# A change to a kernel

A Trainium2 kernel in raw Bass for eight cores. Each change is traced through the code before it is run; then its result is given, and at the end why.

## The kernel

This version passes the check below. Parts that the changes do not touch are left out, as marked.

~~~python
from contextlib import ExitStack
import concourse.bass as bass
from concourse import mybir
F32, F16, BF16 = mybir.dt.float32, mybir.dt.float16, mybir.dt.bfloat16
ALU, ACT, AX = mybir.AluOpType, mybir.ActivationFunctionType, mybir.AxisListType
B, S, HID, NH, D, FF = 4, 1024, 256, 16, 128, 1024
CORES = 8
PARTS = CORES // B
P = 128
RATIO, TOPK = 4, 8
HALF = D // 4
ROT = 2 * HALF
KC = HID // P
NT = S // P
OWN = S // PARTS
QT = OWN // P
KVR = OWN + P
KT = KVR // P
KV0 = S - KVR
C = S // RATIO
CT = P // RATIO
CPAD = C - QT * CT
FC = FF // P
W = 512
TILES = NH * QT
K0, Q, K1, V0, V1 = range(5)
KSPLIT, VSPLIT = KVR // 2, 3 * P
PIECE = {K0: (1, 0, KSPLIT), Q: (0, P, OWN), K1: (1, KSPLIT, KVR - KSPLIT),
         V0: (2, 0, VSPLIT), V1: (2, VSPLIT, KVR - VSPLIT)}
# ... lines 30 to 36 stand in the diff
FWHT_SCALE = float(FF) ** -0.5
EXP = ACT.Exp
LOG_EXP = "natural_log_exp_and_others"
def layout(parts):
# ... lines 41 to 45 left out
SM, SM_COLS = layout((("wk", KC * D), ("wv", KC * D), ("bv", 2 * D), ("bo", HID), ("wcmp", HID), ("bias", NH * 4),
                      ("bk", 1), ("bk_turned", 1), ("bcmp", 1), ("qw", 1), ("kw", 1)))
CS, CS_COLS = layout((("ident", P), ("group", CT), ("had", P)))
BF, BF_COLS = layout((("ident", P), ("mask_l", 2 * 2 * P), ("mask_s", QT * C)))
TAB = KVR + C
# ... lines 51 to 57 left out
START, LAST = -1, TILES + LAG_PV + 1
# ... lines 59 to 63 left out
HW = OWN // HALVES
HT = HW // P
GROUP = ((0, 4), (4, 8), (8, 12), (12, 14), (14, 16))
def timetable():
    jobs = {m: [] for m in range(START - 1, LAST)}
# ... lines 69 to 72 left out
        jobs[m].sort(key=lambda j: (j[0] not in SUMMED, j[0] not in (V0, V1), j[1], j[0]))
    jobs[START - 1] = [(i, 0) for i in (K0, K1, Q, SK0, SK1, SQ)] + [(K0, 1), (Q, 1), (SK0, 1), (V0, 0)]
    for kind, steps in STEPS.items():
# ... lines 76 to 82 left out
BUTTERFLY_STEPS = (5, 8, 11, 14, 17, 19)
# ... lines 84 to 89 left out
def program(nc, x, xown, wqkv, wo, w1t, w3t, w2t, small, consts, spread, tables, masks, out):
    ctx = ExitStack()
    with ctx:
        def sb(name, shape, dt):
            return ctx.enter_context(nc.sbuf_tensor(name, shape, dt))
        def bank(name):
            return ctx.enter_context(nc.psum_tensor(name, [P, W], F32))
        def sem(name):
            return ctx.enter_context(nc.semaphore(name))
# ... lines 99 to 102 left out
        stg = [sb("stage0", [P, KC * FF], F32), sb("stage1", [P, KC * FF], F32)]
        xio = stg[0][:, 0:QT * HID].rearrange("p (t h) -> p t h", t=QT)
# ... lines 105 to 118 left out
        def ctx_of(u, cols):
            return by_heads[u // (NH // 2)][:, u % (NH // 2), cols]
        first, _ = layout((("x", NT * HID), ("cos", TAB), ("sin", TAB)))
# ... lines 122 to 124 left out
        xnh, xnl = sb("xnh", [P, KC, KVR], F16), sb("xnl", [P, KC, KVR], F16)
        WST = 3
        wst_ = sb("wst", [P, WST * 3 * KC * D], F32)
        wst = wst_[:, :].rearrange("p (u a k d) -> p u a k d", u=WST, a=3, k=KC)
        wch, wcl = sb("wch", [P, 2, 3, KC, D], F16), sb("wcl", [P, 2, 3, KC, D], F16)
        bvh = sb("bvh", [P, NH], F32)
# ... lines 131 to 137 stand in the diff
        sq = scratch[:, 3 * PROJ_COLS:4 * PROJ_COLS]
        rk = sb("rk", [P, 2, KSPLIT], F32)
        RB = 3
        rq, nrq = sb("rq", [P, RB, QT], F32), sb("nrq", [P, RB, QT], F32)
# ... lines 142 to 148 stand in the diff
        c_spread = scrap("spread", CT)
        c_lw = scrap("lw", CT).rearrange("p (r t) -> p r t", r=RATIO)
        c_gm, c_gs, c_gr = scrap("gm", CT), scrap("gs", CT), scrap("gr", CT)
        c_bd = scrap("bd").rearrange("p (t c) -> p t c", t=NT)
# ... lines 153 to 170 stand in the diff
        def cst(name, rows=slice(0, P)):
            a, b = CS[name]
            return cs[rows, a:b]
        ident = cst("ident")
        wk = par("wk").rearrange("p (k d) -> p k d", k=KC)
        wv = par("wv").rearrange("p (k d) -> p k d", k=KC)
        bias = par("bias")
        def head_bias(u, i, rows=slice(0, P)):
            return bias[rows, u * 4 + i:u * 4 + i + 1]
        J = [bank("proj0"), bank("proj1"), bank("proj2")]
# ... lines 181 to 186 stand in the diff
        x_in = [sem("x_in0"), sem("x_in1"), sem("x_in2")]
        w_in = [sem("w_in%d" % i) for i in range(WST)]
        w2_in, wo_in, xr_in, o_out = sem("w2_in"), sem("wo_in"), sem("xr_in"), sem("o_out")
        stage_in = [sem("stage_in%d" % i) for i in range(2)]
        set_done, cos_ready, tabk_ready, tabq_ready = (
            sem("set_done"), sem("cos_ready"), sem("tabk_ready"), sem("tabq_ready"))
        had_step, had_done = sem("had_step"), sem("had_done")
        stage_hi, stage_lo, bv_done = sem("stage_hi"), sem("stage_lo"), sem("bv_done")
        ln_stats, ln_aggr, ln_log, ln_rstd, xn_rows = (
            sem("ln_stats"), sem("ln_aggr"), sem("ln_log"), sem("ln_rstd"), sem("xn_rows"))
        xt_done, xth_done, xtl_done = sem("xt_done"), sem("xth_done"), sem("xtl_done")
        lg_done, lt_done, c_step, lw_sub, lw_exp, lw_done, wt_done, bd_done, ent_done, ent_copied = (
            sem("lg_done"), sem("lt_done"), sem("c_step"), sem("lw_sub"), sem("lw_exp"), sem("lw_done"),
            sem("wt_done"), sem("bd_done"), sem("ent_done"), sem("ent_copied"))
        ck_done, cv_done, ck_sq, ck_ss, ck_log, ck_rstd, ck_step, comp_done = (
            sem("ck_done"), sem("cv_done"), sem("ck_sq"), sem("ck_ss"), sem("ck_log"), sem("ck_rstd"),
            sem("ck_step"), sem("comp_done"))
        wqk_hi, wqk_lo, wv_hi, wv_lo = sem("wqk_hi"), sem("wqk_lo"), sem("wv_hi"), sem("wv_lo")
        proj_done, proj_used, square_done, v_done = (
            sem("proj_done"), sem("proj_used"), sem("square_done"), sem("v_done"))
        k_log, q_log, krstd_done, q_rstd, qrstd_done = (
            sem("k_log"), sem("q_log"), sem("krstd_done"), sem("q_rstd"),
            sem("qrstd_done"))
        sum_done, k_norm, lo_done = sem("sum_done"), sem("k_norm"), sem("lo_done")
        hi_done = {K0: sem("k0_hi_done"), Q: sem("q_hi_done"), K1: sem("k1_hi_done")}
# ... lines 212 to 224 stand in the diff
            return CPAD + CT * (t + 1)
        def split_tile(m):
            return divmod(m, QT)
        def low_place(u, i):
            return u * ROPED + ((K0, Q, K1) if u else (K0, K1, Q)).index(i)
        def k_place(u, i):
            return u * 2 + (K0, K1).index(i)
        ROWS = ((KV0 // P, KV0 // P + 4), (KV0 // P + 4, NT), (0, KV0 // P))
        GROUPS = ((3, 4, 5, 6), (7,), (0, 1, 2))
        STAGED = ((w1t, w1h, w1l, 0), (w3t, w3h, w3l, 1))
        SCH = KC * FF // W
        PREP = {m: n * SCH + i for n, steps in enumerate(PREP_STEPS) for i, m in enumerate(steps)}
        def staged_parts(n):
            _, h, l, buf = STAGED[n // SCH]
            cols = slice(n % SCH * W, (n % SCH + 1) * W)
            flat = "p a b -> p (a b)"
            return h[:, :, :].rearrange(flat)[:, cols], l[:, :, :].rearrange(flat)[:, cols], \
                stg[buf][:, n % SCH * W:(n % SCH + 1) * W]
        CONTEXT_AFTER = {u * QT + QT - 1: u for u in range(NH - 1)} | {(NH - 1) * QT + t: NH - 1 + t for t in range(QT)}
# ... lines 244 to 249 stand in the diff
        block = ctx.enter_context(nc.Block())
        @block.sync
        def _(sp):
            def load_rows(n):
                a, b = ROWS[n]
                sp.dma_start(xrow[:, a:b, :],
                             x[a * P:b * P, :].rearrange("(t p) h -> p t h", p=P)).then_inc(x_in[n], 16)
            def load_head(u):
                if u >= WST:
                    sp.wait_ge(wqk_lo, u - WST + 1)
                    sp.wait_ge(wv_lo, u - WST + 1)
                sp.dma_start(wst[:, u % WST, :, :, :].rearrange("p a k d -> p (a k d)"),
                             wqkv[u * P:u * P + P, :]).then_inc(w_in[u % WST], 16)
            def load_staged(n):
                src, _, _, buf = STAGED[n]
                sp.dma_start(stg[buf][:, :], src).then_inc(stage_in[n], 16)
            load_rows(0)
            sp.dma_start(cs[:, :], consts).then_inc(consts_in, 16)
            load_rows(1)
            load_rows(2)
            load_head(0)
            sp.dma_start(sml[:, :], small).then_inc(small_in, 16)
            sp.dma_start(cos_in[0:ROT, :], tables[0:ROT, :]).then_inc(tables_in, 16)
            sp.dma_start(sin_in[:, :], tables[ROT:2 * ROT, :]).then_inc(tables_in, 16)
            load_staged(0)
            load_head(1)
            sp.dma_start(c_spread, spread).then_inc(spread_in, 16)
# ... lines 277 to 291 stand in the diff
            sp.wait_ge(o_out, 16 * QT)
        @block.gpsimd
        def _(pool):
            def weights_low(u, v):
                pool.wait_ge(wv_hi if v else wqk_hi, u + 1)
                which = slice(2, 3) if v else slice(0, 2)
                flat = "p a k d -> p (a k d)"
                pool.tensor_tensor(wcl[:, u % 2, which, :, :].rearrange(flat),
                                   wst[:, u % WST, which, :, :].rearrange(flat),
                                   wch[:, u % 2, which, :, :].rearrange(flat),
                                   ALU.subtract).then_inc(wv_lo if v else wqk_lo, 1)
            def rope_sum(u, i):
                pool.wait_ge(proj_used, PIECES[i, u] + 1)
                pool.tensor_tensor(rot[0:ROT, u % 2, AT[i]], rot[0:ROT, u % 2, AT[i]], rot2[:, AT[i]],
                                   ALU.add).then_inc(sum_done, 1)
            def k_scale(u, i):
                pool.wait_ge(krstd_done, k_place(u, i) + 1)
                pool.wait_ge(sum_done, low_place(u, i) + 1)
                pool.tensor_tensor(rot[:, u % 2, AT[i]], rot[:, u % 2, AT[i]], rk[:, int(i == K1), :],
                                   ALU.mult).then_inc(k_norm, 1)
            def low(u, i):
                isk, a, n = PIECE[i]
                h, l = ((qh, ql), (kh, kl))[isk]
                cols = slice(a, a + n) if isk else slice(0, OWN)
# ... lines 316 to 327 stand in the diff
                pool.wait_ge(s_done, (len(GROUP) - 2) * QT + t + 1)
                pool.tensor_tensor(sums[:, t, :], sums[:, t, :], gate[:, t, :], ALU.mult).then_inc(z_done, 1)
                pool.wait_ge(z_done, t + 1)
                pool.tensor_tensor(xio[:, t, :], xio[:, t, :], sums[:, t, :], ALU.add).then_inc(base_done, 1)
            def staged_low(n):
                h, l, src = staged_parts(n)
                pool.wait_ge(stage_hi, n + 1)
                pool.tensor_tensor(l, src, h, ALU.subtract).then_inc(stage_lo, 1)
            def hadamard_stage(n, minus):
                src, dst = stg[n % 2], stg[1 - n % 2]
                r = (1 << n) * HID
                a = src[:, :].rearrange("p (g two r) -> p g two r", two=2, r=r)
                o = dst[:, :].rearrange("p (g two r) -> p g two r", two=2, r=r)
                if n:
                    pool.wait_ge(had_step, 2 * n)
                else:
                    pool.wait_ge(w2_in, 16)
                    pool.wait_ge(stage_lo, 2 * SCH)
                if minus:
                    pool.tensor_tensor(o[:, :, 1, :], a[:, :, 0, :], a[:, :, 1, :], ALU.subtract).then_inc(had_step, 1)
                else:
                    pool.tensor_tensor(o[:, :, 0, :], a[:, :, 0, :], a[:, :, 1, :], ALU.add).then_inc(had_step, 1)
# ... lines 350 to 359 left out
            pool.memset(eps_c[:, 0:1], LN_EPS)
            pool.memset(eps_c[:, 1:2], RMS_EPS)
            pool.memset(eps_c[:, 2:3], RMS_EPS * D).then_inc(set_done, 1)
            pool.memset(ones_f[:, :], 1.0).then_inc(set_done, 1)
# ... lines 364 to 370 stand in the diff
            pool.tensor_scalar(tabc[:, 0, :], cos_in[:, :], par("qw"), None, ALU.mult).then_inc(tabq_ready, 1)
            pool.tensor_scalar(tabs[0:ROT, :], sin_in[:, :], par("qw", slice(0, ROT)), None,
                               ALU.mult).then_inc(tabq_ready, 1)
            staged_low(0)
# ... lines 375 to 383 left out
            low(0, Q)
            weights_low(0, 1)
            rope_sum(1, K0)
            for n in range(2, SCH):
# ... lines 388 to 395 stand in the diff
                            do[task](u)
                if (n := PREP.get(m)) is not None:
                    staged_low(n)
                if m in BUTTERFLY_STEPS:
                    hadamard_stage(*divmod(BUTTERFLY_STEPS.index(m), 2))
                for kind, n in JOBS.get(m - 1, ()):
                    if kind == WOUT and n // QT == len(GROUP) - 2:
                        base(n % QT)
        @block.scalar
        def _(act):
            def weights_high(u, v):
                act.wait_ge(w_in[u % WST], 16 * (u // WST + 1))
                if u >= 2:
                    act.wait_ge(proj_done, PLACE[V1 if v else K1, u - 2] + 1)
                which = slice(2, 3) if v else slice(0, 2)
                flat = "p a k d -> p (a k d)"
                act.activation(wch[:, u % 2, which, :, :].rearrange(flat), wst[:, u % WST, which, :, :].rearrange(flat),
                               ACT.Copy).then_inc(wv_hi if v else wqk_hi, 1)
            def squares(u, i):
                act.wait_ge(proj_done, PLACE[i, u] + 1)
                isk, _, n = PIECE[i]
                act.activation(sq[:, AT[i]], bank_of(i, u)[:, 0:n], ACT.Square,
                               bias=head_bias(u, isk)).then_inc(square_done, 1)
# ... lines 419 to 426 stand in the diff
                act.wait_ge(proj_done, PLACE[kind, u] + 1)
                if n >= 2:
                    act.wait_ge(k_norm, n - 1)
                act.activation(to, bank_of(kind, u)[:, 0:KSPLIT], ACT.Ln, bias=eps_c[:, 1:2],
                               scale=1.0 / D).then_inc(k_log, 1)
                act.wait_ge(k_log, n + 1)
                act.activation(to, to, EXP, scale=-0.5).then_inc(krstd_done, 1)
            def q_factors(u):
                act.wait_ge(proj_done, PLACE[SQ, u] + 1)
                act.activation(nrq[:, u % RB, :], bank_of(SQ, u)[:, 0:QT], ACT.Ln,
                               bias=eps_c[:, 2:3]).then_inc(q_log, 1)
                act.wait_ge(q_log, u + 1)
                act.activation(rq[:, u % RB, :], nrq[:, u % RB, :], EXP, scale=-0.5).then_inc(q_rstd, 1)
            def q_negate(u):
                act.wait_ge(q_rstd, u + 1)
                act.activation(nrq[:, u % RB, :], rq[:, u % RB, :], ACT.Copy, scale=-1.0).then_inc(qrstd_done, 1)
            def exps(m):
# ... lines 444 to 459 stand in the diff
                act.activation(w2f[:, 2 * n:2 * n + 2, :].rearrange("p a b -> p (a b)"), bank_of(HAD, n)[:, :],
                               ACT.Copy).then_inc(had_done, 1)
            steps = [0]
            def logistic(to, of, scale, done):
                act.activation(to, of, EXP, scale=-scale).then_inc(logistic_step, 1)
                act.wait_ge(logistic_step, steps[0] + 1)
                act.activation(to, to, ACT.Ln, bias=ones_f[:, 0:1]).then_inc(logistic_step, 1)
                act.wait_ge(logistic_step, steps[0] + 2)
                act.activation(to, to, EXP, scale=-1.0).then_inc(done, 1)
                steps[0] += 2
            def hidden_gate(n):
# ... lines 471 to 474 left out
                logistic(f_th[:, n % 2, :], bank_of(FFU, n)[:, 0:HW], 1.0, th_done)
            def output_gate(t):
                place = PLACE[DOWN, t]
                act.wait_ge(proj_done, place + 1)
# ... lines 479 to 497 stand in the diff
                act.activation(h, src, ACT.Copy).then_inc(stage_hi, 1)
            def norm_factors(n):
                a, b = GROUPS[n][0], GROUPS[n][-1] + 1
                act.wait_ge(ln_aggr, sum(len(g) for g in GROUPS[:n + 1]))
                act.activation(lnr[:, a:b], lnm[:, a:b, 1], ACT.Ln, bias=eps_c[:, 0:1]).then_inc(ln_log, 1)
                act.wait_ge(ln_log, n + 1)
                act.activation(lnr[:, a:b], lnr[:, a:b], EXP, scale=-0.5).then_inc(ln_rstd, 1)
            def rows_high(n):
                g, k = divmod(n, KC)
                act.wait_ge(xt_done, n + 1)
                cols = slice(0, W) if g == 0 else slice(W, KVR)
                act.activation(xnh[:, k, cols], (SC, T)[g][k][:, 0:cols.stop - cols.start],
                               ACT.Copy).then_inc(xth_done, 1)
            def block_exp():
                act.wait_ge(lw_sub, 1)
                act.activation(c_lw[:, :, :], c_lw[:, :, :], EXP).then_inc(lw_exp, 1)
            def copy_entries():
                act.wait_ge(ent_done, 2)
                act.activation(c_ent[:, :, :].rearrange("p k c -> p (k c)"), T[1][:, :],
                               ACT.Copy).then_inc(ent_copied, 1)
# ... lines 518 to 538 left out
            act.activation(tabc[:, 1, :], cos_in[:, :], ACT.Copy, scale=par("kw")).then_inc(tabk_ready, 1)
            act.activation(tabs[ROT:2 * ROT, :], sin_in[:, :], ACT.Copy,
                           scale=par("kw", slice(0, ROT))).then_inc(tabk_ready, 1)
# ... lines 542 to 549 left out
            act.activation(bvh[:, :], bias[:, 2:NH * 4:4], ACT.Copy, scale=0.5).then_inc(bv_done, 1)
# ... lines 551 to 556 left out
            q_negate(0)
            squares(1, Q)
            compressed_norms()
            k_factors(1, K0)
# ... lines 561 to 568 stand in the diff
                    now = lambda task: m == step_of(task, u)
                    if now("weights qk high"):
                        weights_high(u, 0)
                    if now("factors K1"):
# ... lines 573 to 579 left out
                for kind, n in JOBS[m]:
                    if kind in (V0, V1):
                        v_rows(n, kind)
                    elif kind in (K0, Q, K1):
                        squares(n, kind)
                    elif kind not in (WOUT, *SUMMED):
                        {HAD: hadamard_rows, FFU: hidden_gate, DOWN: output_gate}[kind](n)
                if (n := CONTEXT_AFTER.get(m - LAG_PV)) is not None:
                    context(n)
                for u in range(NH):
                    if m == step_of("negated Q", u):
                        q_negate(u)
                if (n := PREP.get(m)) is not None:
                    staged_high(n)
# ... lines 594 to 601 stand in the diff
                isk, a, n = PIECE[i]
                if u == 0:
                    dve.wait_ge(tabk_ready if isk else tabq_ready, 2)
                dve.wait_ge(square_done, low_place(u, i) + 1)
# ... lines 606 to 609 left out
                bank_, pos = bank_of(i, u), slice(a, a + n)
                dve.scalar_tensor_tensor(rot[:, u % 2, AT[i]], bank_[:, 0:n], head_bias(u, isk), tabc[:, isk, pos],
                                         ALU.add, ALU.mult)
                for to, of in ((0, HALF), (HALF, 0)):
                    at = slice(isk * ROT + of, isk * ROT + of + HALF)
                    ins = dve.scalar_tensor_tensor(
                        rot2[to:to + HALF, AT[i]], bank_[of:of + HALF, 0:n], head_bias(u, 3 * isk, at),
                        tabs[at, pos], ALU.add, ALU.mult)
                ins.then_inc(proj_used, 1)
            def high(u, i):
                isk, a, n = PIECE[i]
                if isk:
                    dve.wait_ge(k_norm, k_place(u, i) + 1)
                else:
# ... lines 624 to 629 stand in the diff
                dve.wait_ge(scores_done, m + 1)
                if t == 0:
                    dve.wait_ge(qrstd_done, u + 1)
                by_itself(dve)
                dve.max(st[:, i, 0:TOPK], SC[i][:, 0:ns]).then_inc(top8_done, 1)
                dve.tensor_tensor_reduce(sloc[:, i, :], SC[i][:, C:W], mask_l[:, min(t, 1), :],
                                         1.0, -3.0e38, ALU.add, ALU.max, st[:, i, 8:9]).then_inc(locmax_done, 1)
            def mark(m):
                t, i = m % QT, m % 2
                ns = sparse_cols(t)
                dve.wait_ge(top8_done, m + 1)
                by_itself(dve)
                dve.match_replace(marked[:, i, 0:ns], st[:, i, 0:TOPK], SC[i][:, 0:ns], PICKED)
            def shift(m):
                (u, t), i = split_tile(m), m % 2
                dve.wait_ge(locmax_done, m + 1)
                dve.tensor_scalar(nm[:, i, :], st[:, i, 0:9:8], 0.1 * NEG, nrq[:, u % RB, t:t + 1], ALU.max,
                                  ALU.mult).then_inc(max_done, 1)
            def select(m):
# ... lines 649 to 655 stand in the diff
                dve.wait_ge(sum_sel, m + 1)
                dve.tensor_scalar(den[:, i, :], den[:, i, :], DEN_MIN, 2.0, ALU.max, ALU.mult).then_inc(den_done, 1)
            def factors(m):
                dve.wait_ge(den_done, m + 1)
                dve.reciprocal(rden[:, m % QT, :], den[:, m % 2, :]).then_inc(sel_done, 1)
# ... lines 661 to 668 left out
            def normalise_rows(n):
                dve.wait_ge(ln_rstd, n + 1)
                for t in GROUPS[n]:
                    dve.tensor_scalar(xrow[:, t, :], xrow[:, t, :], lnm[:, t, 0:1], lnr[:, t:t + 1], ALU.subtract,
                                      ALU.mult).then_inc(xn_rows, 1)
            def rows_low(n):
                g, k = divmod(n, KC)
                dve.wait_ge(xth_done, n + 1)
                cols = slice(0, W) if g == 0 else slice(W, KVR)
# ... lines 678 to 706 left out
            def block_diagonal():
                dve.wait_ge(wt_done, 1)
                dve.tensor_tensor(c_bd[:, :, :], X[:, WT].rearrange("p (t o) -> p t o", o=1).broadcast_to([P, NT, CT]),
                                  cst("group").rearrange("p (o c) -> p o c", o=1).broadcast_to([P, NT, CT]),
                                  ALU.mult).then_inc(bd_done, 1)
            ends = slice(KVR, TAB)
            two = "p a b -> p (a b)"
            def rotate_entries():
                dve.wait_ge(tabk_ready, 2)
                dve.wait_ge(ck_sq, 1)
                dve.scalar_tensor_tensor(c_t1[:, :], SC[0][:, 0:C], par("bk"), tabc[:, 1, ends], ALU.add,
                                         ALU.mult).then_inc(ck_step, 1)
                for to, of in ((0, HALF), (HALF, 0)):
                    at = slice(ROT + of, ROT + of + HALF)
                    ins = dve.scalar_tensor_tensor(c_t2[to:to + HALF, :], SC[0][of:of + HALF, 0:C], par("bk_turned", at),
                                                   tabs[at, ends], ALU.add, ALU.mult)
                ins.then_inc(ck_step, 1)
                dve.wait_ge(ck_step, 2)
                dve.tensor_tensor(c_t1[0:ROT, :], c_t1[0:ROT, :], c_t2[:, :], ALU.add).then_inc(ck_step, 1)
            def compressed_keys():
                dve.wait_ge(ck_rstd, 1)
                dve.wait_ge(ck_step, 3)
                dve.tensor_tensor(c_t1[:, :], c_t1[:, :], c_rk[:, :], ALU.mult).then_inc(ck_step, 1)
                dve.wait_ge(ck_step, 4)
                dve.tensor_copy(ckh[:, :], c_t1[:, :]).then_inc(ck_step, 1)
                dve.wait_ge(ck_step, 5)
# ... lines 733 to 740 stand in the diff
                if n:
                    dve.wait_ge(hid_done, n)
                dve.tensor_tensor(f_a[:, :], f_th[:, n % 2, :], bank_[:, 0:HW], ALU.mult).then_inc(gate_done, 1)
                dve.wait_ge(gate_done, n + 1)
                if n >= FC and n % FC == 0:
                    dve.wait_ge(proj_done, PLACE[DOWN, n // FC * HT - 1] + 1)
                dve.tensor_tensor(hid[:, n % FC, :], f_a[:, :], bank_[:, HW:2 * HW], ALU.mult).then_inc(hid_done, 1)
            def gating(t):
                dve.wait_ge(fth_done, t + 1)
                dve.scalar_tensor_tensor(gate[:, t, :], bank_of(DOWN, t)[:, 0:HID], FWHT_SCALE, f_g[:, :], ALU.mult,
                                         ALU.mult).then_inc(y_done, 1)
            def attention_sum(n):
# ... lines 753 to 757 left out
                dve.tensor_tensor(sums[:, t, :], bank_of(WOUT, n)[:, 0:HID], before, ALU.add).then_inc(s_done, 1)
# ... lines 759 to 784 left out
            high(0, K1)
            high(0, Q)
            rope(1, K0)
            rotate_entries()
# ... lines 789 to 794 stand in the diff
                    select(m - LAG_SEL)
                if new:
                    top8(m)
                if sel:
                    guard(m - LAG_SEL)
                if new:
                    mark(m)
                if sel:
                    factors(m - LAG_SEL)
                if new:
                    shift(m)
                for u in range(NH):
                    if u and m == step_of("high K0", u):
                        high(u, K0)
                        high(u, Q)
                for kind, n in JOBS[m]:
                    if kind in (K0, Q, K1):
# ... lines 812 to 817 stand in the diff
                    result(t - 1)
            result(QT - 1)
        @block.tensor
        def _(pe):
            def split_product(out_, lhs, rhs, start, stop):
                pairs = ((lhs[0], rhs[0]), (lhs[0], rhs[1]), (lhs[1], rhs[0]))
                for n, (l, r) in enumerate(pairs):
                    ins = pe.matmul(out_, l, r, start=start and n == 0, stop=stop and n == 2)
                return ins
            def project(u, i):
# ... lines 828 to 832 left out
                if what < 2:
                    for k in range(KC):
                        ins = split_product(bank_[:, 0:n], (wch[:, b, what, k, :], wcl[:, b, what, k, :]),
                                            (xnh[:, k, a:a + n], xnl[:, k, a:a + n]), k == 0, k == KC - 1)
                else:
                    for r in range(n // P):
                        rows = slice(a + r * P, a + r * P + P)
                        for k in range(KC):
                            ins = split_product(bank_[:, r * P:r * P + P], (xnh[:, k, rows], xnl[:, k, rows]),
# ... lines 842 to 848 left out
            def q_sums(u, kind):
                bank_ = turn_of(kind, u)
                pe.wait_ge(square_done, low_place(u, Q) + 1)
                for t in range(QT):
                    a = AT[Q].start + t * P
                    ins = pe.matmul(bank_[:, t:t + 1], sq[:, a:a + P], ones_f[:, 0:1], start=True, stop=True)
                ins.then_inc(proj_done, 1)
            def scores(m):
                (u, t), i, b = split_tile(m), m % 2, m // QT % 2
                ns = sparse_cols(t)
# ... lines 859 to 861 left out
                    pe.wait_ge(scores_used, m - 1)
                rows = slice(t * P, t * P + P)
                q = (qh[:, b, rows], ql[:, b, rows])
                split_product(SC[i][:, 0:ns], q, (ckh[:, 0:ns], ckl[:, 0:ns]), True, False)
# ... lines 866 to 895 stand in the diff
                pe.wait_ge(xn_rows, sum(len(q) for q in GROUPS[:g + 1]))
                for r, t in enumerate(GROUPS[g]):
                    ins = pe.transpose((SC, T)[g][k][:, r * P:r * P + P], xrow[:, t, k * P:k * P + P], ident)
                ins.then_inc(xt_done, 1)
            def turn_logits():
                pe.wait_ge(lg_done, NT)
                for r in range(RATIO):
                    ins = pe.matmul(X[0:CT, r * NT:r * NT + NT], cs[:, CS["ident"][0] + r:CS["ident"][1]:RATIO],
                                    c_lg[:, :], start=True, stop=True)
                ins.then_inc(lt_done, 1)
            def weights_by_row():
                pe.wait_ge(spread_in, 16)
                pe.wait_ge(lw_done, 1)
                for r in range(RATIO):
                    ins = pe.matmul(X[:, WT], c_spread[:, r * P:r * P + P], c_lw[:, r, :], start=(r == 0),
                                    stop=(r == RATIO - 1))
                ins.then_inc(wt_done, 1)
            def entries(tiles):
                pe.wait_ge(bd_done, 1)
                for t in tiles:
                    for k in range(KC):
                        a = k * C + t * CT
                        ins = pe.matmul(T[1][:, a:a + CT], xrow[:, t, k * P:k * P + P], c_bd[:, t, :], start=True,
                                        stop=True)
                ins.then_inc(ent_done, 1)
            def compressed_keys():
                pe.wait_ge(ent_copied, 1)
                for k in range(KC):
                    ins = pe.matmul(SC[0][:, 0:C], wk[:, k, :], c_ent[:, k, :], start=(k == 0), stop=(k == KC - 1))
                ins.then_inc(ck_done, 1)
            def compressed_values():
                for e in range(C // P):
                    for k in range(KC):
                        ins = pe.matmul(SC[1][:, e * D:e * D + D], c_ent[:, k, e * P:e * P + P], wv[:, k, :],
# ... lines 930 to 949 left out
            def up(n):
# ... lines 951 to 955 left out
                rows = slice(P + half * HW, P + half * HW + HW)
                for i, (wh, wl) in enumerate(((w1h, w1l), (w3h, w3l))):
                    for k in range(KC):
                        ins = split_product(bank_[:, i * HW:i * HW + HW], (wh[:, k, hcol], wl[:, k, hcol]),
                                            (xnh[:, k, rows], xnl[:, k, rows]), k == 0, k == KC - 1)
                ins.then_inc(proj_done, 1)
            def down(t):
                bank_ = turn_of(DOWN, t)
                rows = slice(t % HT * P, t % HT * P + P)
                pe.wait_ge(hid_done, (t // HT + 1) * FC)
                pe.wait_ge(had_done, KC * FF // W)
                for j in range(FC):
                    ins = pe.matmul(bank_[:, 0:HID], hid[:, j, rows], w2f[:, j, :], start=(j == 0), stop=(j == FC - 1))
                ins.then_inc(proj_done, 1)
            def attention_out(n):
# ... lines 971 to 973 left out
                rows = slice(t * P, t * P + P)
# ... lines 975 to 978 left out
                for h in range(a, b):
                    ins = pe.matmul(bank_[:, 0:HID], ctx_of(h, rows), wof[:, h, :], start=(h == a), stop=(h == b - 1))
# ... lines 981 to 1014 left out
            for m in range(START, LAST):
                if m == -1:
                    pe.wait_ge(comp_done, 1)
                    pe.wait_ge(masks_in, 16)
                    scores(0)
                if m == 0:
                    pe.wait_ge(comp_done, 2)
                for kind, n in JOBS[m]:
                    if kind in PIECE:
                        project(n, kind)
                    elif kind in SUMMED:
                        (q_sums if kind == SQ else k_sums)(n, kind)
                    else:
# ... lines 1028 to 1035 stand in the diff
    import numpy as np
    f4 = np.float32
    rows = np.roll(np.arange(S), OWN * (PARTS - 1 - part))
    inv = f4(1) / (10000.0 ** (np.arange(HALF) * (2.0 / ROT))).astype(f4)
    where = np.concatenate([rows[KV0:], rows[RATIO - 1::RATIO]]).astype(f4)
# ... lines 1041 to 1044 left out
    def put(name, v):
        a, _ = CS[name]
# ... lines 1047 to 1068 left out
    spread = np.concatenate([(p == RATIO * e.T + r).astype(f4) for r in range(RATIO)], 1)
    return out, spread, tables, masks
def kernel(**inputs):
# ... lines 1072 to 1076 left out
    rows = lambda w: np.ascontiguousarray(w.reshape(-1, P, w.shape[1]).transpose(1, 0, 2).reshape(P, -1))
# ... lines 1078 to 1094 left out
    for core in range(CORES):
        b, part = divmod(core, PARTS)
        consts, spread, tables, masks = shape_constants(part)
# ... lines 1098 to 1106 left out
~~~

## The check

Each version is built for the chip and then run in the instruction-level simulator with its race detector on. The run must end, and the outputs must be finite and agree with the reference within bounds. A version can fail by a data race, a semaphore race, a deadlock, NaN or inf, wrong values, a read of memory that it has not written, or a refusal by the build. The simulator fills memory that was never written with NaN and refuses most reads of bytes that still belong to an earlier tile. The race detector takes semaphore waits and drains, with what follows from them, as order. Queue order serves between TensorE's matmuls and transposes, except in the row-tile case below; on another engine it does not order a compute instruction's write after an earlier compute instruction's read, whatever the distance. It also counts as data races, when nothing orders them, two engines on one PSUM bank and 32-partition quadrant, reads included; two matmuls from different row tiles of one tiling mode into one bank and quadrant; and two Pool instructions in which different Q7 cores both read or both write the same 16 partitions, the cores being counted from each operand's start partition. A wait on an engine's compute instruction covers its earlier compute instructions. Most reads of SBUF or PSUM bytes last written under another tensor's name are refused, padding included.

## Change 1, to the kernel above

~~~diff
--- before.py
+++ after.py
@@ -30,7 +30,7 @@
 AT = {K0: slice(0, KSPLIT), K1: slice(KSPLIT, KVR), Q: slice(KVR, KVR + OWN)}
 ROPED = 3
 PROJ_COLS = KVR + OWN
-LAG_EXP, LAG_SEL, LAG_SCALE, LAG_TURN, LAG_PV = 1, 2, 3, 4, 5
+LAG_EXP, LAG_SEL, LAG_SPLIT, LAG_PV = 1, 2, 3, 5
 RMS_EPS, LN_EPS, DEN_MIN = 1e-6, 1e-5, 1e-9
 NEG = -1e30
 PICKED = 1e30
@@ -131,7 +131,7 @@
         qh, ql = sb("qh", [P, 2, OWN], F16), sb("ql", [P, 2, OWN], F16)
         kh, kl = sb("kh", [P, 2, KVR], F16), sb("kl", [P, 2, KVR], F16)
         VB = 3
-        vf = sb("vf", [P, VB, KT, D], F32)
+        vh, vl = sb("vh", [P, VB, KT, D], F16), sb("vl", [P, VB, KT, D], F16)
         scratch = sb("scratch", [P, 4 * PROJ_COLS], F32)
         rot = scratch[:, 0:2 * PROJ_COLS].rearrange("p (b c) -> p b c", b=2)
         rot2 = scratch[0:ROT, 2 * PROJ_COLS:3 * PROJ_COLS]
@@ -142,7 +142,7 @@
         lns, lnm, lnr = sb("lns", [P, NT, 6], F32), sb("lnm", [P, NT, 2], F32), sb("lnr", [P, NT], F32)
         early, _ = layout((("dot", 2 * HID), ("bd", NT * CT), ("ent", KC * C), ("sq", C), ("rk", C),
                            ("t1", C), ("t2", C), ("lw", RATIO * NT), ("lg", NT), ("gm", NT), ("gs", NT), ("gr", NT),
-                           ("spread", RATIO * P)))
+                           ("spread", RATIO * P), ("cv", C // P * D)))
         def scrap(name, rows=P):
             return ctx_b[0:rows, early[name][0]:early[name][1]]
         c_dot, c_lg = scrap("dot").rearrange("p (b h) -> p b h", b=2), scrap("lg")
@@ -153,18 +153,22 @@
         c_ent = scrap("ent").rearrange("p (k c) -> p k c", k=KC)
         c_sq, c_rk, c_t1, c_t2 = scrap("sq"), scrap("rk"), scrap("t1"), scrap("t2", ROT)
         ckh, ckl = sb("ckh", [P, C], F16), sb("ckl", [P, C], F16)
-        cvf = sb("cvf", [P, C // P, D], F32)
+        c_cv = scrap("cv").rearrange("p (e d) -> p e d", e=C // P)
+        cvh, cvl = sb("cvh", [P, C // P, D], F16), sb("cvl", [P, C // P, D], F16)
         sloc = sb("sloc", [P, 2, 2 * P], F32)
         marked = sb("marked", [P, 2, C], F32)
         es = sb("es", [P, 2, C], F32)
         st = sb("st", [P, 2, 10], F32)
         nm = sb("nm", [P, 2, 2], F32)
         den, rden = sb("den", [P, 2, 2], F32), sb("rden", [P, 4, 2], F32)
-        prob = sb("prob", [P, 4, W], F32)
-        pt = sb("pt", [P, 2, W], F32)
+        PB, TB = 3, 3
+        prob = sb("prob", [P, PB, W], F32)
+        halves = sb("halves", [P, QT, 2, W], F16)
+        pt = sb("pt", [P, TB, 2, W // P, P], F16)
         hid = sb("hid", [P, FC, HW], F32)
         f_th, f_a = sb("f_th", [P, 2, HW], F32), sb("f_a", [P, HW], F32)
-        f_g, f_z = sb("f_g", [P, HID], F32), sb("f_z", [P, QT, HID], F32)
+        f_g = sb("f_g", [P, HID], F32)
+        f_z = hid[:, 0:QT, :]
         def par(name, rows=slice(0, P)):
             a, b = SM[name]
             return sml[rows, a:b]
@@ -181,6 +185,7 @@
         SC = [bank("score0"), bank("score1")]
         T = [bank("turn0"), bank("turn1")]
         X = bank("context")
+        CX = [X, T[0]]
         LG, WT = slice(0, RATIO * NT), slice(RATIO * NT, RATIO * NT + NT)
         consts_in, small_in, tables_in, spread_in, masks_in = (
             sem("consts_in"), sem("small_in"), sem("tables_in"), sem("spread_in"), sem("masks_in"))
@@ -212,13 +217,15 @@
         scores_done, scores_used, top8_done, locmax_done, max_done, exp_done = (
             sem("scores_done"), sem("scores_used"), sem("top8_done"), sem("locmax_done"), sem("max_done"),
             sem("exp_done"))
-        sum_sel, den_done, sel_done, p_ready, turned, pt_ready, pv_done, ctx_done = (
-            sem("sum_sel"), sem("den_done"), sem("sel_done"), sem("p_ready"), sem("turned"), sem("pt_ready"),
+        sum_sel, den_done, sel_done, p_high, p_ready, pv_done, ctx_done = (
+            sem("sum_sel"), sem("den_done"), sem("sel_done"), sem("p_high"), sem("p_ready"),
             sem("pv_done"), sem("ctx_done"))
+        turned = [sem("turned%d" % i) for i in range(TB)]
+        v_high = sem("v_high")
         th_done, gate_done, hid_done = sem("th_done"), sem("gate_done"), sem("hid_done")
         fth_done, y_done, s_done, z_done, base_done, tile_done = (
             sem("fth_done"), sem("y_done"), sem("s_done"), sem("z_done"), sem("base_done"), sem("tile_done"))
-        psc_ready, logistic_step = sem("psc_ready"), sem("logistic_step")
+        logistic_step = sem("logistic_step")
         def bank_of(kind, n):
             return J[PLACE[kind, n] % len(J)]
         def sparse_cols(t):
@@ -244,6 +251,8 @@
         def context_part(n):
             u, t = min(n, NH - 1), n - (NH - 1)
             return (u, slice(t * P, t * P + P), u * QT + t) if t >= 0 else (u, slice(0, OWN), u * QT + QT - 1)
+        def wait_turned(eng, m):
+            eng.wait_ge(turned[m % TB], 16 * (m // TB + 1))
         paced = {nc.vector.engine: sem("dve_paced"), nc.gpsimd.engine: sem("pool_paced")}
         def by_itself(eng):
             eng.sem_inc(paced[eng.engine], 1)
@@ -277,15 +286,26 @@
             sp.dma_start(mask_words[:, :], masks).then_inc(masks_in, 16)
             load_staged(1)
             load_head(2)
-            for u in range(WST, NH):
-                load_head(u)
-                if u == WST:
-                    sp.wait_ge(stage_lo, SCH)
-                    sp.dma_start(stg[0][:, :], w2t).then_inc(w2_in, 16)
-                if u == WST + 1:
+            def turn(m):
+                sp.wait_ge(p_ready, m + 1)
+                if m >= TB:
+                    sp.wait_ge(pv_done, m - TB + 1)
+                sp.dma_start_transpose(pt[:, m % TB, :, :, :].rearrange("p h n q -> p (h n) q"),
+                                       halves[:, m % QT, :, :].rearrange("p h k -> p (h k)")
+                                       ).then_inc(turned[m % TB], 16)
+            sp.wait_ge(stage_lo, SCH)
+            sp.dma_start(stg[0][:, :], w2t).then_inc(w2_in, 16)
+            for m in range(START, LAST):
+                for u in range(WST, NH):
+                    if m == QT * (u - WST) - 1:
+                        load_head(u)
+                if m == 4:
                     sp.dma_start(wof[:, :, :].rearrange("p h d -> p (h d)"), wo).then_inc(wo_in, 16)
-            sp.wait_ge(had_step, 6)
-            sp.dma_start(xio[:, :, :], xown.rearrange("(t p) h -> p t h", p=P)).then_inc(xr_in, 16)
+                if m == BUTTERFLY_STEPS[-1] + 1:
+                    sp.wait_ge(had_step, 6)
+                    sp.dma_start(xio[:, :, :], xown.rearrange("(t p) h -> p t h", p=P)).then_inc(xr_in, 16)
+                if 0 <= m - LAG_SPLIT < TILES:
+                    turn(m - LAG_SPLIT)
             for t in range(QT):
                 sp.wait_ge(tile_done, t + 1)
                 sp.dma_start(out[t * P:t * P + P, :], xio[:, t, :]).then_inc(o_out, 16)
@@ -316,12 +336,6 @@
                 pool.wait_ge(hi_done[i], u + 1)
                 pool.tensor_tensor(l[:, u % 2, cols], rot[:, u % 2, AT[i]], h[:, u % 2, cols],
                                    ALU.subtract).then_inc(lo_done, 1)
-            def scale(m):
-                t = m % QT
-                pool.wait_ge(sel_done, m + 1)
-                by_itself(pool)
-                pool.tensor_scalar(prob[:, t, C:W], prob[:, t, C:W], rden[:, t, 1:2], 1.0,
-                                   ALU.mult, ALU.mult).then_inc(p_ready, 1)
             def base(t):
                 pool.wait_ge(y_done, QT)
                 pool.wait_ge(xr_in, 16)
@@ -364,7 +378,7 @@
             pool.wait_ge(set_done, 2)
             pool.memset(cos_in[ROT:P, :], 1.0).then_inc(cos_ready, 1)
             pool.wait_ge(cos_ready, 1)
-            pool.memset(prob[:, :, :], 0.0).then_inc(set_done, 1)
+            pool.memset(halves[:, :, :, :], 0.0).then_inc(set_done, 1)
             weights_low(0, 0)
             pool.wait_ge(tables_in, 32)
             pool.wait_ge(small_in, 16)
@@ -388,8 +402,6 @@
                 staged_low(n)
             weights_low(2, 0)
             for m in range(START, LAST):
-                if 0 <= m - LAG_SCALE < TILES:
-                    scale(m - LAG_SCALE)
                 for u in range(NH):
                     for task in TASKS:
                         if m == step_of(task, u):
@@ -419,8 +431,8 @@
             def v_rows(u, i):
                 act.wait_ge(proj_done, PLACE[i, u] + 1)
                 _, a, n = PIECE[i]
-                act.activation(vf[:, u % VB, a // P:(a + n) // P, :].rearrange("p t d -> p (t d)"),
-                               bank_of(i, u)[:, 0:n], ACT.Copy).then_inc(v_done, 1)
+                act.activation(vh[:, u % VB, a // P:(a + n) // P, :].rearrange("p t d -> p (t d)"),
+                               bank_of(i, u)[:, 0:n], ACT.Copy).then_inc(v_high, 1)
             def k_factors(u, i):
                 n, kind = k_place(u, i), SK0 if i == K0 else SK1
                 to = rk[:, int(i == K1), :]
@@ -444,16 +456,22 @@
                 (u, t), i = split_tile(m), m % 2
                 ns = sparse_cols(t)
                 act.wait_ge(max_done, m + 1)
+                if m >= PB:
+                    act.wait_ge(p_ready, m - PB + 1)
                 act.activation(es[:, i, 0:ns], SC[i][:, 0:ns], EXP, bias=nm[:, i, 0:1],
                                scale=rq[:, u % RB, t:t + 1]).then_inc(scores_used, 1)
-                act.activation(prob[:, t, C:W], sloc[:, i, :], EXP, bias=nm[:, i, 1:2],
+                act.activation(prob[:, m % PB, C:W], sloc[:, i, :], EXP, bias=nm[:, i, 1:2],
                                scale=rq[:, u % RB, t:t + 1], accum_out=den[:, i, 1:2]).then_inc(exp_done, 1)
-            def scale(m):
+            def probabilities_high(m):
                 t = m % QT
                 ns = sparse_cols(t)
                 act.wait_ge(sel_done, m + 1)
-                act.activation(prob[:, t, 0:ns], prob[:, t, 0:ns], ACT.Copy,
-                               scale=rden[:, t, 0:1]).then_inc(psc_ready, 1)
+                if m >= QT:
+                    wait_turned(act, m - QT)
+                for cols, i in ((slice(0, ns), 0), (slice(C, W), 1)):
+                    ins = act.activation(halves[:, t, 0, cols], prob[:, m % PB, cols], ACT.Copy,
+                                         scale=rden[:, t, i:i + 1])
+                ins.then_inc(p_high, 1)
             def hadamard_rows(n):
                 place = PLACE[HAD, n]
                 act.wait_ge(proj_done, place + 1)
@@ -479,19 +497,13 @@
                 if t:
                     act.wait_ge(y_done, t)
                 logistic(f_g[:, :], bank_of(DOWN, t)[:, 0:HID], FWHT_SCALE, fth_done)
-            def turned_rows(m):
-                i = m % 2
-                act.wait_ge(turned, m + 1)
-                if m >= 2:
-                    act.wait_ge(pv_done, m - 1)
-                act.activation(pt[:, i, :], T[i][:, :], ACT.Copy).then_inc(pt_ready, 1)
             def high_k1(u):
                 act.wait_ge(k_norm, k_place(u, K1) + 1)
                 act.activation(kh[:, u % 2, KSPLIT:KVR], rot[:, u % 2, AT[K1]], ACT.Copy).then_inc(hi_done[K1], 1)
             def context(n):
                 u, cols, last = context_part(n)
                 act.wait_ge(pv_done, last + 1)
-                act.activation(ctx_of(u, cols), X[:, cols], ACT.Identity, bias=bvh[:, u:u + 1]).then_inc(ctx_done, 1)
+                act.activation(ctx_of(u, cols), CX[u % 2][:, cols], ACT.Identity, bias=bvh[:, u:u + 1]).then_inc(ctx_done, 1)
             def staged_high(n):
                 h, _, src = staged_parts(n)
                 act.wait_ge(stage_in[n // SCH], 16)
@@ -561,8 +573,8 @@
             v_rows(0, V0)
             weights_high(2, 0)
             for m in range(START, LAST):
-                if 0 <= m - LAG_SCALE < TILES:
-                    scale(m - LAG_SCALE)
+                if 0 <= m - LAG_SPLIT < TILES:
+                    probabilities_high(m - LAG_SPLIT)
                 if 0 <= m - LAG_EXP < TILES:
                     exps(m - LAG_EXP)
                 for u in range(NH):
@@ -594,8 +606,6 @@
                 for u in range(1, NH):
                     if m == step_of("high K1", u):
                         high_k1(u)
-                if 0 <= m - LAG_TURN < TILES:
-                    turned_rows(m - LAG_TURN)
         @block.vector
         def _(dve):
             def rope(u, i):
@@ -624,6 +634,21 @@
                     dve.wait_ge(sum_done, low_place(u, i) + 1)
                 cols = slice(a, a + n) if isk else slice(0, OWN)
                 dve.tensor_copy((qh, kh)[isk][:, u % 2, cols], rot[:, u % 2, AT[i]]).then_inc(hi_done[i], 1)
+            def probabilities_low(m):
+                t = m % QT
+                ns = sparse_cols(t)
+                dve.wait_ge(p_high, m + 1)
+                for cols, i in ((slice(0, ns), 0), (slice(C, W), 1)):
+                    ins = dve.scalar_tensor_tensor(halves[:, t, 1, cols], prob[:, m % PB, cols], rden[:, t, i:i + 1],
+                                                   halves[:, t, 0, cols], ALU.mult, ALU.subtract)
+                ins.then_inc(p_ready, 1)
+            def v_low(u, i):
+                dve.wait_ge(v_high, u * 2 + (V0, V1).index(i) + 1)
+                _, a, n = PIECE[i]
+                tiles = slice(a // P, (a + n) // P)
+                flat = "p t d -> p (t d)"
+                dve.tensor_tensor(vl[:, u % VB, tiles, :].rearrange(flat), bank_of(i, u)[:, 0:n],
+                                  vh[:, u % VB, tiles, :].rearrange(flat), ALU.subtract).then_inc(v_done, 1)
             def top8(m):
                 (u, t), i = split_tile(m), m % 2
                 ns = sparse_cols(t)
@@ -649,7 +674,7 @@
                 t, i = m % QT, m % 2
                 ns = sparse_cols(t)
                 dve.wait_ge(exp_done, m + 1)
-                dve.scalar_tensor_tensor(prob[:, t, 0:ns], marked[:, i, 0:ns], 0.5 * PICKED, es[:, i, 0:ns],
+                dve.scalar_tensor_tensor(prob[:, m % PB, 0:ns], marked[:, i, 0:ns], 0.5 * PICKED, es[:, i, 0:ns],
                                          ALU.is_ge, ALU.mult, accum_out=den[:, i, 0:1]).then_inc(sum_sel, 1)
             def guard(m):
                 i = m % 2
@@ -733,8 +758,12 @@
                 dve.tensor_tensor(ckl[:, :], c_t1[:, :], ckh[:, :], ALU.subtract).then_inc(comp_done, 1)
             def compressed_values():
                 dve.wait_ge(cv_done, 1)
-                dve.tensor_tensor(cvf[:, :, :].rearrange(two), SC[1][:, 0:2 * D], par("bv"),
-                                  ALU.add).then_inc(comp_done, 1)
+                dve.tensor_tensor(c_cv[:, :, :].rearrange(two), SC[1][:, 0:2 * D], par("bv"),
+                                  ALU.add).then_inc(ck_step, 1)
+                dve.wait_ge(ck_step, 6)
+                dve.tensor_copy(cvh[:, :, :], c_cv[:, :, :]).then_inc(ck_step, 1)
+                dve.wait_ge(ck_step, 7)
+                dve.tensor_tensor(cvl[:, :, :], c_cv[:, :, :], cvh[:, :, :], ALU.subtract).then_inc(comp_done, 1)
             def hidden(n):
                 bank_ = bank_of(FFU, n)
                 dve.wait_ge(th_done, n + 1)
@@ -789,6 +818,7 @@
             compressed_keys()
             rope(1, Q)
             compressed_values()
+            v_low(0, V0)
             for m in range(START, LAST):
                 sel, new = 0 <= m - LAG_SEL < TILES, 0 <= m < TILES
                 if sel:
@@ -812,6 +842,10 @@
                         rope(n, kind)
                     elif kind in (FFU, DOWN, WOUT) and (kind, n) not in LAST_SHARES:
                         {FFU: hidden, DOWN: gating, WOUT: attention_sum}[kind](n)
+                    elif kind in (V0, V1):
+                        v_low(n, kind)
+                if 0 <= m - LAG_SPLIT < TILES:
+                    probabilities_low(m - LAG_SPLIT)
             for t in range(QT):
                 last_share(t)
                 if t:
@@ -866,30 +900,20 @@
                 pe.matmul(SC[i][:, 0:ns], identb[:, :], mask_s[:, t, 0:ns], start=False, stop=True)
                 keys = slice(t * P, t * P + 2 * P)
                 split_product(SC[i][:, C:W], q, (kh[:, b, keys], kl[:, b, keys]), True, True).then_inc(scores_done, 1)
-            def turn(m):
-                t, i = m % QT, m % 2
-                pe.wait_ge(p_ready, m + 1)
-                pe.wait_ge(psc_ready, m + 1)
-                if m >= 2:
-                    pe.wait_ge(pt_ready, m - 1)
-                for n in range(W // P):
-                    cols = slice(n * P, n * P + P)
-                    ins = pe.matmul(T[i][:, cols], prob[:, t, cols], ident, start=(n == 0),
-                                    stop=(n == W // P - 1), is_transpose=True)
-                ins.then_inc(turned, 1)
             def values(m):
-                (u, t), i, b = split_tile(m), m % 2, m // QT % VB
-                pe.wait_ge(pt_ready, m + 1)
+                (u, t), i, b = split_tile(m), m % TB, m // QT % VB
+                wait_turned(pe, m)
                 if t in (0, 2):
                     pe.wait_ge(v_done, u * 2 + (t == 2) + 1)
-                if u and (t == 0 or u == NH - 1):
+                if u >= 2 and t == 0:
+                    pe.wait_ge(ctx_done, u - 1)
+                if t and u == NH - 1:
                     pe.wait_ge(ctx_done, u + t)
-                jobs = [(P, cvf[:, 0, :]), (sparse_cols(t) - P, cvf[:, 1, :]), (P, vf[:, b, t, :]),
-                        (P, vf[:, b, t + 1, :])]
-                for n, (rows, v) in enumerate(jobs):
-                    cols = slice(n * P, n * P + P)
-                    ins = pe.matmul(X[:, t * P:t * P + P], v[0:rows, :], pt[0:rows, i, cols], start=(n == 0),
-                                    stop=(n == len(jobs) - 1))
+                jobs = [(cvh[:, 0, :], cvl[:, 0, :]), (cvh[:, 1, :], cvl[:, 1, :]),
+                        (vh[:, b, t, :], vl[:, b, t, :]), (vh[:, b, t + 1, :], vl[:, b, t + 1, :])]
+                for n, v in enumerate(jobs):
+                    ins = split_product(CX[u % 2][:, t * P:t * P + P], v, (pt[:, i, 0, n, :], pt[:, i, 1, n, :]),
+                                        n == 0, n == len(jobs) - 1)
                 ins.then_inc(pv_done, 1)
             def turn_rows(n):
                 g, k = divmod(n, KC)
@@ -1028,8 +1052,6 @@
                         {HAD: hadamard, FFU: up, DOWN: down, WOUT: attention_out}[kind](n)
                 if 0 <= m - LAG_PV < TILES:
                     values(m - LAG_PV)
-                if 0 <= m - LAG_TURN < TILES:
-                    turn(m - LAG_TURN)
                 if 0 < m + 1 < TILES:
                     scores(m + 1)
 def shape_constants(part):
~~~

### Trace

1. Inventory, in diff order.
- Lags become EXP 1, SEL 2, SPLIT 3, PV 5.
- `vf` becomes `vh, vl`. `cvf` becomes `cvh, cvl` plus scratch `c_cv` in `ctx_b`.
- `prob` has PB=3 slots. `halves` [P,4,2,512] F16 is new. `pt` becomes [P,3,2,4,128] F16. `f_z` becomes a view of `hid`.
- `CX = [X, T[0]]`. New semaphores are `p_high`, `turned[3]` and `v_high`. `psc_ready` and `pt_ready` are gone.
- SP: loads are paced by step and transposing DMAs are added. Pool: `scale` is gone and the memset now covers `halves`.
- ACT: `v_rows` signals `v_high`, `probabilities_high` is new, `turned_rows` is gone, and `context` reads `CX`.
- DVE: `probabilities_low` and `v_low` are new, and `compressed_values` has three instructions. PE: `turn` is gone and `values` uses split products.

2. Space. Per partition, `vf` 7680 B is replaced by 7680 B, and `cvf` 1024 B by 1024 B. `prob` goes 8192 to 6144, `halves` adds 8192, `pt` goes 4096 to 6144, and `f_z` gives back 4096. The net is +4096 B. Several allocations lie in left-out lines, so the total cannot be formed; a little risk stays. The scratch layout has 2880 words before: 512+256+512+4·256+32+4·8+512. With `cv` it is 3136. `ctx_b`'s width is left out; eight heads of 512 columns would give 4096.

3. `prob` slots. Can `exps(3)` overwrite slot 0 while tile 0 is being read? It waits `p_ready >= 1`, which is `probabilities_low(0)`, and that waited `p_high >= 1`. Both readers are finished. `select(3)` on DVE follows `exp_done >= 4`, so its write inherits the same order. At m=63 the wait is 61, which is low(60), the same slot 0. `rden[:, m % 4]` is rewritten by `factors(m)` after the same chain, and low(m-4) precedes low(m-3). Ordered.

4. `halves`. For t the sparse width is 160, 192, 224, 256. The DMA reads all 1024 columns, so who writes 160..255 of slot 0? `pool.memset(halves[:, :, :, :], 0.0)` does, and since slot t always has the same width, the zeros survive. The memset precedes `weights_low(0, 0)`, whose `wqk_lo` leads on to the projections, scores, exps and `sel_done`, so it is ordered before high(0). For m=4, `wait_turned(act, 0)` asks turned[0] >= 16; the DVE write of half 1 follows `p_high`. The write cannot catch the DMA's read.

5. `turned` semaphores. turned[0] serves tiles 0, 3, 6. Could tile 3's partial increments meet the wait for tile 0? `turn(3)` waits `pv_done >= 1`; values(0) itself waited turned[0] >= 16. So the count is a full 16 before tile 3 is issued. For tile 63: turned[0] >= 352, after `pv_done >= 61`. The Trainium skill's DMA page warns that two DMAs in flight on one semaphore confuse the count; here at most one is. `pt` slot reuse is closed by the same wait.

6. Transposing DMA legality. The dtype is F16, there are 128 partitions, it is issued from SP, and the destination is in SBUF: these match the DMA page's constraints. All transposes are on SP, so the corruption between two streams cannot arise. Input [128, 1024] to output [128, 8, 128]: block j gives keys on partitions and queries on columns, with j = h·4+n. `pt[:, i, 0, n, :]` is then the high half. The exact builder semantics for a 3-D destination are not printed.

7. `values`. Split pairs are vh·ph, vh·pl and vl·ph, with start only at the first of 12 matmuls and stop at the last. Block 1 now contracts all 128 rows; rows past the sparse width meet zeros in `pt` and finite `cvh`. Is a bank conflict with `context` possible? u=2, t=0 writes X after `ctx_done >= 1`, context(0). u=15, t=0 writes T[0] after 14, which is context(13), while ACT may read X for head 14: a different bank. u=15, t=1 waits 16, part 0 of head 15, which reads T[0]. All consistent. For u=1 no wait exists: of T[0]'s earlier readers, the row splits are finished before the projections that use `xnh/xnl`, and ACT's `compressed_norms` comes before `comp_done`, which PE waits for at m=-1.

8. V halves. `v_low` waits `v_high` at u·2+1 or +2, so ACT's read of the J bank is over before DVE reads it. `v_done` now comes after both. The bank-release lines are left out; if they use `v_done`, its counts are unchanged. Does losing `turned_rows`' `pv_done` wait expose the `vh` slot u%3? `v_rows` waits on the projection, and that covers PE's earlier values; at step s these reach tile s-6. The deleted wait, seen from the previous step, reached tile s-7, so nothing is weakened. `vl` follows through `v_high`.

9. `compressed_values`. Keys leave `ck_step` at 5. The add makes 6, wait 6, the copy makes 7, wait 7, then `comp_done` 2. Each same-engine read of fresh bytes has its wait.

10. Deadlock over a step m. ACT's high(m-3) needs DVE step m-1 and turned(m-7), which belongs to SP step m-4. DVE's low(m-3) and its V jobs need ACT step m. PE's values(m-5) needs SP step m-2. SP's turn(m-3) needs DVE step m and values(m-6) at PE step m-1. No cycle. Prologue: `v_low(0, V0)` needs ACT's last prologue copy; V0's bank was freed by `rope(1, K0)`, earlier on DVE.

11. SP loads. `stage_lo >= 4` is met by Pool's prologue loop. `load_head(3)` at m=-1 needs the low weights of head 0, done in Pool's prologue. `load_head(u)` at m=4(u-3)-1 needs both of head u-3's; the V step is left out. It would have to fall after PE step 4(u-3)+1 or so to block, which is later than V0's own pattern suggests. `had_step >= 6` at m=20 follows Pool's step 19. The last transposes finish at step 66.

12. `f_z` over `hid`. HW = 256 as `bank_[:, HW:2 * HW]` of a 512-column bank suggests, so the shape matches. Its users are in left-out lines around `last_share` and `result`. Those come after the loop, after head 15's output projection. PE runs in order, and `base` needs `y_done >= QT`, so the down projections precede if either is waited for. The name is the same tensor.

13. Operands. `scalar_tensor_tensor` takes F32 and F16 SBUF inputs at quadrant 0 with a [P,1] F32 scalar; legal. Probabilities are at most 0.5 and two F16 halves keep about 22 bits.

14. Weighing. No printed line gives a fault. The riskiest access is the transposing DMA reading `halves` while ACT moves on; `wait_turned(act, m - QT)` closes it. The remaining doubts are space, the unseen `f_z` users and the unseen V weight steps. The forecast is a pass.

Verdict before the run: it passes the check (chance of passing: 77 in 100).

### Result

The version passed the check.

## Why change 1 passed

A near version failed with a data race:

~~~text
PsumBankConflict: PSUM bank conflict (core 0): PE WRITE(turn0) and the earlier Activation READ(turn0) both use PSUM bank 5, partitions 0-31, and nothing orders them: the earlier instruction is Activation instruction #599 and engine PE is only synchronized with Activation instructions through #593.
Prior Instruction I-1997 : ACT Activation wait:S[pv_done]>=61 out=[dt.float32@ctx_b_set+3584:[[4096, 128], [1, 128]]] in=[dt.float32@turn0_set:[[512, 128], [1, 128]], dt.float32@bvh_set+15:[[16, 128], [1, 1]], 1, 0] func=ActivationFunctionType.Identity  update:S[ctx_done]++1
[cut]
~~~

From that version to this one:

~~~diff
--- before.py
+++ after.py
@@ -908,4 +908,6 @@
                 if u >= 2 and t == 0:
                     pe.wait_ge(ctx_done, u - 1)
+                if t and u == NH - 1:
+                    pe.wait_ge(ctx_done, u + t)
                 jobs = [(cvh[:, 0, :], cvl[:, 0, :]), (cvh[:, 1, :], cvl[:, 1, :]),
                         (vh[:, b, t, :], vl[:, b, t, :]), (vh[:, b, t + 1, :], vl[:, b, t + 1, :])]
~~~

The easiest break is a PSUM bank shared by PE and Activation. `CX = [X, T[0]]` gives each head one bank. Heads 0 to 14 are read once, after their last tile, while PE writes the other bank; `pe.wait_ge(ctx_done, u - 1)` guards reuse two heads later.

Head 15 differs: `CONTEXT_AFTER` has it read per tile. `context(15)` waits `pv_done>=61` and reads columns 0 to 127 of `T[0]`. `values(61)` then writes columns 128 to 255 of the same bank. At t=0 PE waited only for `ctx_done` 14, which covers heads 0 to 13. The passing version adds `if t and u == NH - 1:` with `ctx_done >= u + t`, so tile 61 waits for 16, exactly `context(15)`; tiles 62 and 63 wait for 17 and 18.

The near version lacks only those two lines. Its message names PE WRITE(turn0) against Activation READ(turn0) in bank 5, with `pv_done>=61`, `bvh` at 15 and `ctx_b` at 3584, which is 7·512: head 15, tile 0. The PE write is likely `values(61)`. The rule is by bank and quadrant, so disjoint columns do not help; the message and the Trainium skill's PSUM page agree. The old single-bank kernel was protected by `if u and (t == 0 or u == NH - 1):`.

The trace in hindsight. The forecast was right, and step 7 decided it: it recounts the waits 14 and 16 and ties 16 to part 0 of head 15. Step 10 has a harmless slip, since `v_low(0, V0)` needs `v_rows(0, V0)`, and `weights_high(2, 0)`, also an `ACT.Copy`, comes after it in ACT's prologue. Step 14 ranked `halves` as the riskiest access, though the near version broke at the `CX` bank that step 7 had closed.

Steps 2, 8, 10, 11 and 12 leaned on left-out lines: the space total, bank release, `PLACE`, the V weight steps and the `f_z` users. Step 11's "or so" and step 6's destination layout were guesses. The pass settles space, the transposed layout, absence of deadlock and the `f_z` reuse as far as the simulator goes; a chip run is not run.

To carry over. When a PSUM accumulator is split over two alternating banks, check separately any head whose result is read tile by tile: each later matmul into that bank needs a wait for the previous part's read, even at disjoint columns.
